# A change to a kernel

A Trainium2 kernel in raw Bass. Each change is traced through the code before it is run; then its result is given, and at the end why.

## The inputs

From the reference program:

~~~python
kernel_name = 'mk_xattn_ffn_d2_seqx_r8_4cc5ed'
~~~

The reference program's inputs, by name, type and shape:

~~~text
x: float32 [32, 128, 128]
ctx_1024: float32 [32, 128, 128]
mask_BxSxS2_ik1: int32 [32, 128, 128]
L0_xattn_Wq: float32 [128, 128]
L0_xattn_Wk: float32 [128, 128]
L0_xattn_Wv: float32 [128, 128]
L0_xattn_Wo: float32 [128, 128]
L0_ffn_W1: float32 [512, 128]
L0_ffn_b1: float32 [512]
L0_ffn_W2: float32 [128, 512]
L0_ffn_b2: float32 [128]
L1_xattn_Wq: float32 [128, 128]
L1_xattn_bq: float32 [128]
L1_xattn_Wk: float32 [32, 128]
L1_xattn_bk: float32 [32]
L1_xattn_Wv: float32 [32, 128]
L1_xattn_bv: float32 [32]
L1_xattn_Wo: float32 [128, 128]
L1_xattn_bo: float32 [128]
L1_xattn_ln_g: float32 [128]
L1_xattn_ln_b: float32 [128]
L1_ffn_wg_red: float32 [16, 128]
L1_ffn_wg: float32 [8, 16]
L1_ffn_w1: float32 [8, 128, 512]
L1_ffn_b1: float32 [8, 512]
L1_ffn_w2: float32 [8, 512, 128]
L1_ffn_b2: float32 [8, 128]
~~~

## The kernel

This version passes the check below. Parts that the changes do not touch are left out, as marked.

~~~python
from contextlib import ExitStack
from functools import partial
import numpy as np
import concourse.bass as bass
from concourse import mybir
ALU = mybir.AluOpType
ACT = mybir.ActivationFunctionType
AX = mybir.AxisListType
F32 = mybir.dt.float32
BF16 = mybir.dt.bfloat16
F16 = mybir.dt.float16
I32 = mybir.dt.int32
B, S, D = 32, 128, 128
HEADS, DK = 16, 8
KV1 = 4
FF = 512
FC = FF // 128
EXPERTS, GATE = 8, 16
QUARTERS = 4
HQ = HEADS // QUARTERS
PAIR = 2 * S
PAIRS = B // 2
BODY = 6
AHEAD = 8
START = -4
EARLY = 8
NB = (B - AHEAD) // BODY
QSLOT = (0, 0, 1, 0, 1, 2)
KSLOT = (0, 1, 0, 2, 1, 0)
SLOTS = len(QSLOT)
FIRST_SLOTS, LAST_SLOTS = (0, 2), (1, 4, 3, 5)
ONES = float(np.uint32(0x3F803F80).view(np.float32))
STRIDE = 8
MAXROW = SLOTS
TILE = 64
VW = DK + 1
VCOL = 32
KV = 2 * KV1 * DK
GROUPS1 = B // 4
HALF = VCOL // 2
GROUPS_AT = {2: -2, 3: 3, 4: 6, 5: 9, 6: 12}
GROUPS = ((0, 2), (2, 8), (8, 16), (16, 20), (20, 24), (24, 28), (28, 32))
SCALE = float(1.0 / np.sqrt(np.float32(DK)))
MASKED = -float(2.0 ** 100)
LN_EPS = 1e-5
RW = 2 * D + 4
SCORE_AT, TOKEN_AT = 2 * D, 2 * D + 1
TOKENS = B * S
BLOCKS = B + EXPERTS - 1
DUMMIES = BLOCKS - B
REGION = TOKENS + 128
TURNS = 3
SLOTS_OF_P = 3
UNITS = ((0, 6), (6, 12), (12, 18), (18, 22), (22, 26), (26, 28), (28, 30), (30, 32))
UNIT_AT = {end + 3: n for n, (_, end) in enumerate(UNITS)}
SPREAD, HALF_SPREAD = 3, 4
PICKED_AT = {at + (2 if n < SPREAD else 1 if n < HALF_SPREAD else 0): n for at, n in UNIT_AT.items()}
MOST = max(end - lo for lo, end in UNITS)
LAST = B + 6
BIG_ROUND = 12582912.0
def build(nc, a, out):
    ctx = ExitStack()
    with ctx:
        def sb(name, shape, dt=F32):
            return ctx.enter_context(nc.sbuf_tensor(name, shape, dt))
        sems = {}
        def sem(name):
            if name not in sems:
                sems[name] = ctx.enter_context(nc.semaphore(name))
            return sems[name]
        def count(value):
            return max(value, 0) if isinstance(value, int) else value
        SCORE = ctx.enter_context(nc.psum_tensor("score", [128, 2, 512], F32))
        SCORET = ctx.enter_context(nc.psum_tensor("scoreT", [128, 2, 512], F32))
        bank = [SCORE[:, 0, :], SCORE[:, 1, :], SCORET[:, 0, :], SCORET[:, 1, :]]
        bank += [ctx.enter_context(nc.psum_tensor(f"bank{i}", [128, 512], F32)) for i in range(4, 8)]
        PVOUT = bank[4]
        MAXT = bank[7][:, 264:328].bitcast(BF16)
        XNT, VAL = bank[5][:, 0:PAIR], bank[5][:, PAIR:PAIR + D + KV]
        HEADED = bank[4][:, PAIR:PAIR + HEADS * HALF]
        QK = bank[6]
        OUTT, OUTP, OUTX = bank[7][:, 0:128], bank[7][:, 136:264], bank[6][:, 272:408]
        SUMS, FOLD = bank[7][:, 328:330], bank[7][:, 376:512]
        RANKS = bank[7][:, 376:376 + MOST * EXPERTS]
        BASE = bank[6][:, PAIR:PAIR + 2 * EXPERTS]
        XR = sb("XR", [128, B, RW])
        X = XR[:, :, D:2 * D]
        LX = XR[:, :, D - EXPERTS:2 * D]
        LOGITS = XR[:, :, D - EXPERTS:D]
        MASK = XR[:].bitcast(BF16)[:, :, 0:S]
        eye = sb("eye", [128, 128])
        eyeb = sb("eyeb", [128, 128], BF16)
        ones = sb("ones", [128, 128])
        warm = sb("warm", [128, 1])
        negI = sb("negI", [128, 128], BF16)
        upper = sb("upper", [128, 128], BF16)
        cosT = sb("cosT", [128, 128])
        sinT = sb("sinT", [128, 128])
        W0 = sb("W0", [128, 5, 128])
        WV = sb("WV", [128, D + KV])
        W1Q = sb("W1Q", [128, 128])
        W1X = sb("W1X", [128, EXPERTS + 128])
        W1OT = sb("W1OT", [128, 128])
        W1G = sb("W1G", [128, EXPERTS + 128])
        lnb = sb("lnb", [128, 128])
        bob = sb("bob", [128, 128])
        bias1 = sb("bias1", [128, EXPERTS + 128])
        Wcp = sb("Wcp", [128, EXPERTS])
        Wc = sb("Wc", [128, EXPERTS])
        cols = sb("cols", [128, 8])
        rowsb = sb("rowsb", [128, 3, 128])
        F1 = sb("F1", [128, FF])
        F1b = sb("F1b", [128, FC])
        F2 = sb("F2", [128, FC, 128])
        WGR = sb("WGR", [GATE, 128])
        wgr = sb("wgr", [EXPERTS, GATE])
        ME = sb("ME", [128, EXPERTS, FF + FC + D])
        M2 = sb("M2", [128, EXPERTS, FC, 128])
        adj = M2[:].bitcast(I32).rearrange("p e c n -> p (e c) n")
        rank = sb("rank", [128, EXPERTS])
        ctxT = [sb(f"ctxT{i}", [128, PAIR]) for i in range(3)]
        xst = sb("xst", [128, B, 6])
        xmv = sb("xmv", [128, B, 2])
        xrs = sb("xrs", [128, B])
# ... lines 125 to 127 left out
        xsh = sb("xsh", [128, B])
# ... lines 129 to 199 left out
        before = sb("before", [128, 128], F16)
# ... lines 201 to 268 left out
        def body_steps(step, first, end, before=None):
# ... lines 270 to 301 left out
        def _(sp):
# ... lines 303 to 414 left out
            for s in range(BODY):
                lo, end = BODY * s, min(BODY * s + BODY, B)
                sp.wait_ge(sem("mask_made"), end // 2)
                for to, at in ((0, TILE), (TILE, 0)):
                    sp.dma_start(SWAPPED[to:to + TILE, s, 0:end - lo, :], MASK[at:at + TILE, lo:end, :]).then_inc(sem("mask_swapped"), 16)
# ... lines 420 to 446 left out
        def _(pe):
# ... lines 448 to 452 left out
            def attention(L, folds={}):
# ... lines 454 to 461 left out
                        pe.wait_ge(sem("xn_ready"), 2 * (p + P0) + 2)
# ... lines 463 to 470 left out
                        mm.then_inc(sem("xn_transposed"), 1)
# ... lines 472 to 497 left out
                def project_k(k, half):
                    p, b = pair(k), turn(k)
                    if is_pair(p):
# ... lines 501 to 504 left out
                        at = SCORE[:, 0, :] if isinstance(p, int) and p == 0 else QK
                        mm = nc.tensor.matmul(at[:, half * PAIR:(half + 1) * PAIR], W0[:, 2 + half, :], ctxT[b][:],
# ... lines 507 to 527 left out
                def masks_of_scoresT(t):
                    for c in range(2):
                        for r in range(2):
                            at = r ^ c
                            rows_ = (MASK[:, t, :], swapped(t))[c][halves(r), :]
                            nc.tensor.matmul(SCORET[:, r, :].rearrange("p (h q) -> p h q", h=HQ)[:, :, halves(at)], rows_,
# ... lines 534 to 584 left out
                def pv(t, half, k):
# ... lines 586 to 595 left out
                    for r in range(2):
                        c = half * 2 + r
                        for i in range(HQ):
                            at = (packed_head(c, i) if L == 0 else c) * VCOL - r * HALF
                            mm = nc.tensor.matmul(PVOUT[VCOL * i:VCOL * (i + 1), half * 128:(half + 1) * 128],
                                                  Vc[:, k % BODY, at:at + VCOL],
# ... lines 602 to 824 left out
        def _(act):
            act.wait_ge(sem("ones_set"), 1)
            nc.scalar.activation(warm[:], ones[:, 0:1], ACT.Exp).then_inc(sem("warm"), 1)
            def attention(L):
# ... lines 829 to 832 left out
                        act.wait_ge(sem("xn_transposed"), p + P0 + 1)
# ... lines 834 to 863 left out
                def exps(t, half, k):
                    if is_batch(t):
# ... lines 866 to 869 left out
                        at = 2 * p_slot(L, k, half)
                        nc.scalar.activation(P32[:, at:at + 2, :], SCORET[:], ACT.Exp, scale=SCALE).then_inc(sem("exp_done"), 1)
# ... lines 872 to 888 left out
                def normalise(k, tiles):
                    p = pair(k)
                    if is_pair(p):
                        if L == 0:
                            group = next(g for g, (_, end) in enumerate(GROUPS) if 2 * p < end)
                            act.wait_ge(sem("shifted0"), 2 * group + 2)
                        else:
                            act.wait_ge(sem("shifted1"), p + 1)
                        act.wait_ge(sem("xn_transposed"), count(p + P0))
                        for i in tiles:
                            x = X[:, 2 * p + i, :] if isinstance(p, int) else X[:, bass.ds(p * 2 + i, 1), :].rearrange("p o d -> p (o d)")
                            at = slice(2 * p + i, 2 * p + i + 1) if isinstance(p, int) else bass.ds(p * 2 + i, 1)
                            nc.scalar.activation(xn[:, i, :], x, ACT.Identity, bias=xsh[:, at], scale=xrs[:, at]
                                                 ).then_inc(sem("xn_ready"), 1)
                def gate_exp(tile):
                    n = unit_of(tile)
                    at = slice(tile, tile + 1)
                    act.wait_ge(sem("m_shifted"), n + 1)
                    act.wait_ge(sem("logits_centred"), n + 1)
                    nc.scalar.activation(ex[:, tile - UNITS[n][0], :], lg[:, tile - UNITS[n][0], :], ACT.Exp, scale=mrstd[:, at]
                                         ).then_inc(sem("gate_exp"), 1)
                def normalise_out(tile):
                    n = unit_of(tile)
                    at = slice(tile, tile + 1)
                    act.wait_ge(sem("m_shifted"), n + 1)
                    act.wait_ge(sem("logits_centred"), n + 1)
                    nc.scalar.activation(XR[:, tile, 0:D], X[:, tile, :], ACT.Identity, bias=mshift[:, at], scale=mrstd[:, at]
# ... lines 916 to 1035 left out
        def _(pool):
# ... lines 1037 to 1051 left out
            def x_shift(name, tiles, n, index):
                nc.gpsimd.tensor_tensor(xsd[:, tiles], xmv[:, tiles, 1], powers[:, 5:6].broadcast_to([128, n]), ALU.add
                                        ).then_inc(sem(name + "_rstd"), 1)
                pool.wait_ge(sem(name + "_rstd"), 3 * index + 1)
                nc.gpsimd.tensor_tensor(xrs[:, tiles], xsd[:, tiles], powers[:, 0:1].broadcast_to([128, n]), ALU.pow
                                        ).then_inc(sem(name + "_rstd"), 1)
                pool.wait_ge(sem(name + "_rstd"), 3 * index + 2)
                nc.gpsimd.tensor_tensor(xsh[:, tiles], xmv[:, tiles, 0], xrs[:, tiles], ALU.mult).then_inc(sem(name + "_rstd"), 1)
                pool.wait_ge(sem(name + "_rstd"), 3 * index + 3)
                nc.gpsimd.tensor_tensor(xsh[:, tiles], zero[:, 0:n], xsh[:, tiles], ALU.subtract).then_inc(sem(name), 2)
# ... lines 1062 to 1064 left out
            def x_group(g):
                lo, end = GROUPS[g]
                pool.wait_ge(sem("x0_stats"), 2 * end)
                x_shift("shifted0", slice(lo, end), end - lo, g)
            def x_rstd(g):
                lo, end = GROUPS[g]
                tiles, n = slice(lo, end), end - lo
                pool.wait_ge(sem("x0_stats"), 2 * end)
                nc.gpsimd.tensor_tensor(xsd[:, tiles], xmv[:, tiles, 1], powers[:, 5:6].broadcast_to([128, n]), ALU.add
                                        ).then_inc(sem("shifted0_rstd"), 1)
                pool.wait_ge(sem("shifted0_rstd"), 2 * g + 3)
                nc.gpsimd.tensor_tensor(xrs[:, tiles], xsd[:, tiles], powers[:, 0:1].broadcast_to([128, n]), ALU.pow
                                        ).then_inc(sem("shifted0_rstd"), 1)
            def attention(L):
# ... lines 1079 to 1087 left out
                        nc.gpsimd.tensor_tensor(full[which][:], rotA[which], rotB[which], ALU.add).then_inc(sem(f"{nm}_full"), 1)
                def cut(k, which):
                    p = pair(k)
                    if is_pair(p) and not by_vector(p, which):
                        nm = "qk"[which]
                        pc = pieces[turn(k)][:, 3 * which:3 * which + 3, :]
                        h, f, r = pc[:, 0, :], full[which][:], rest[which][:]
                        pool.wait_ge(sem(f"{nm}_high"), p + P0 + 1)
                        nc.gpsimd.tensor_tensor(pc[:, 1, :], f, h, ALU.subtract).then_inc(sem(f"{nm}_pieces"), 1)
                        nc.gpsimd.tensor_tensor(r, f, h, ALU.subtract).then_inc(sem(f"{nm}_pieces"), 1)
                        pool.wait_ge(sem(f"{nm}_pieces"), 3 * (p + P0) + 2)
                        nc.gpsimd.tensor_tensor(pc[:, 2, :], r, pc[:, 1, :], ALU.subtract).then_inc(sem(f"{nm}_pieces"), 1)
                def split_max(t, k):
                    if is_batch(t):
                        nm = negmax[:, k % 2]
                        pool.wait_ge(sem("maxima"), 2 * (t + T0) + 2)
                        pool.wait_ge(sem("negmax_transposed"), count(t + T0))
                        nc.gpsimd.tensor_tensor(negp[:, :, 0, :], nm, zero[:, 0:HEADS].rearrange("p (r h) -> p r h", r=2), ALU.add).then_inc(sem("negmax_split"), 1)
                        pool.wait_ge(sem("negmax_split"), 4 * (t + T0) + 1)
                        nc.gpsimd.tensor_tensor(negrest[:], nm, negp[:, :, 0, :], ALU.subtract).then_inc(sem("negmax_split"), 1)
                        nc.gpsimd.tensor_tensor(negp[:, :, 1, :], nm, negp[:, :, 0, :], ALU.subtract).then_inc(sem("negmax_split"), 1)
                        pool.wait_ge(sem("negmax_split"), 4 * (t + T0) + 3)
                        nc.gpsimd.tensor_tensor(negp[:, :, 2, :], negrest[:], negp[:, :, 1, :], ALU.subtract).then_inc(sem("negmax_split"), 1)
                def out_rstd(u):
                    if is_pair(u):
                        tiles = slice(2 * u % BODY, 2 * u % BODY + 2)
                        pool.wait_ge(sem("out_norm1"), 8 * u + 8)
                        pool.wait_ge(sem("attn_added"), count(2 * u + 2 + B - BODY))
                        nc.gpsimd.tensor_tensor(orstd[:, tiles], omv[:, tiles, 1], powers[:, 5:7], ALU.add).then_inc(sem("out_rstd"), 1)
                        pool.wait_ge(sem("out_rstd"), 2 * u + 1)
                        nc.gpsimd.tensor_tensor(orstd[:, tiles], orstd[:, tiles], powers[:, 0:2], ALU.pow).then_inc(sem("out_rstd"), 1)
                def add_bias(k):
                    p = pair(k)
                    if is_pair(p):
                        pool.wait_ge(sem("xn_ready"), 2 * (p + P0) + 2)
                        pool.wait_ge(sem("base_read"), p + 1)
                        x = LX[:, 2 * p:2 * p + 2, :]
                        nc.gpsimd.tensor_tensor(x, x, bias1[:].unsqueeze(1).broadcast_to([128, 2, EXPERTS + 128]), ALU.add
                                                ).then_inc(sem("x_biased"), 1)
                def own_values(k):
                    p, j = pair(k), k % BODY
                    if is_pair(p):
                        v = Vc[:, j:j + 2, 0:KV1 * VCOL].rearrange("p b (h e) -> p b h e", e=VCOL)[:, :, :, 0:DK]
                        bias = rowsb[:, 0, 0:KV1 * DK].rearrange("p (h d) -> p h d", d=DK).unsqueeze(1).broadcast_to([128, 2, KV1, DK])
                        pool.wait_ge(sem("kv_ready"), B)
                        pool.wait_ge(sem("pv_done"), max(2 * B, 4 * (p + P0) - 8))
                        nc.gpsimd.tensor_tensor(v, KVT[:, 1, 2 * p:2 * p + 2, :].rearrange("p b (h d) -> p b h d", d=DK), bias, ALU.add
                                                ).then_inc(sem("v1_ready"), 1)
                def mean_rstd(n):
                    tiles = slice(*UNITS[n])
                    m = UNITS[n][1] - UNITS[n][0]
                    rs = mrstd[:, tiles]
                    pool.wait_ge(sem("m_aggregated"), UNITS[n][1])
                    nc.gpsimd.tensor_tensor(rs, mmv[:, tiles, 1], powers[:, 5:6].broadcast_to([128, m]), ALU.add).then_inc(sem("m_rstd"), 1)
                    pool.wait_ge(sem("m_rstd"), 2 * n + 1)
                    nc.gpsimd.tensor_tensor(rs, rs, powers[:, 0:1].broadcast_to([128, m]), ALU.pow).then_inc(sem("m_rstd"), 1)
                def scattered_at(t):
                    late = {27: (13, 14), 28: (15, 16), 29: (17, 18), 30: (19, 20), 31: (21, 22), 32: (23, 24, 25), 33: (26, 27), 35: (28, 29),
                            37: (30, 31)}
                    return late.get(t, (t - 14,) if t < 27 else ())
                def scatter(t):
                    if is_batch(t):
                        n = unit_of(t)
                        pool.wait_ge(sem("slots_ready"), n + 1)
                        pool.wait_ge(sem("scored"), n + 1)
                        pool.wait_ge(sem("m_normal"), t + 1)
                        nc.gpsimd.indirect_dma_start(out=rows_d, out_offset=bass.IndirectOffsetOnAxis(ap=sloti[:, t:t + 1], axis=0),
                                                     in_=XR[:, t, :], in_offset=None).then_inc(sem("scattered"), 16)
                def step(t, j):
                    split_max(t + 1, j + 1)
                    if L and j % 2 == 1:
                        out_rstd((t - 3) // 2)
                    elif L:
                        cut(j + 4, 0)
                    elif j % 2 == 0:
                        cut(j + 4, 1)
                    else:
                        cut(j + 5, 0)
                    if L == 0:
                        if j % 2 == 0:
                            whole(j + 6, 0)
                        else:
                            whole(j + 5, 1)
                        for g, at in GROUPS_AT.items():
                            if t == at:
                                x_rstd(g)
                    if L:
                        if j % 2 == 1:
                            own_values(j + 3)
                            add_bias(j + 3)
                        if t in UNIT_AT:
                            mean_rstd(UNIT_AT[t])
                        for i in scattered_at(t):
                            scatter(i)
                return step
            step = attention(0)
            for i in range(2):
                nc.gpsimd.memset(stack[i][:].bitcast(F32)[:, :, 0, :], 0.0).then_inc(sem("stacks_cleared"), 1)
            x_group(0)
            x_group(1)
            for t in range(-AHEAD, START):
                run(step, t)
            early = attention(1)
            def ffn_rstd(p, b):
                if is_pair(p):
                    rstd_of("f_xn_ready", p, 2, fmv[:, b], frstd[:, b], 2)
            def ffn_bias(p):
                if is_pair(p):
                    pool.wait_ge(sem("f_xn_ready"), 2 * p + 2)
                    x = X[:, 2 * p:2 * p + 2, :] if isinstance(p, int) else X[:, bass.ds(p * 2, 2), :]
                    nc.gpsimd.tensor_tensor(x, x, rowsb[:, 2:3, :].broadcast_to([128, 2, 128]), ALU.add).then_inc(sem("f_biased"), 1)
            def fill_rot():
                pool.wait_ge(sem("q_full"), PAIRS)
                pool.wait_ge(sem("k_full"), PAIRS)
                nc.gpsimd.memset(rot[:], ONES).then_inc(sem("rot_filled"), 1)
            def low_keys(n):
                at = slice(n * 512, (n + 1) * 512)
                pool.wait_ge(sem("k1_pieces"), 2 * n + 2)
                nc.gpsimd.tensor_tensor(k1pieces[:, 2, at], k1rest, k1pieces[:, 1, at], ALU.subtract).then_inc(sem("k1_low"), 1)
            def ffn_step(p, b):
                ffn_rstd(p + 4, b)
                ffn_bias(p + 2)
                if p in (4, 5):
                    low_keys(p - 4)
                run_early(early, p)
                if b == 1:
                    pool.wait_ge(sem("x1_stats"), 4 * p + 4)
                    x_shift("shifted1", slice(2 * p - 2, 2 * p + 2), 4, p // 2)
                    x_deviation(slice(2 * p - 2, 2 * p + 2), p // 2)
            def gate_norm():
                pool.wait_ge(sem("gate_unit"), 2)
                nc.gpsimd.tensor_tensor(wgn[:, 1:2], wgn[:, 0:1], powers[0:EXPERTS, 4:5], ALU.pow).then_inc(sem("gate_norm"), 1)
            body_steps(step, START, B + 3, {B - 7: gate_norm,
                                            B - 3: partial(ffn_rstd, 0, 0), B - 2: partial(ffn_rstd, 1, 1),
                                            B - 1: partial(ffn_rstd, 2, 0), B + 1: partial(ffn_rstd, 3, 1)})
            pool.wait_ge(sem("weights_loaded"), LOADED)
            pool.wait_ge(sem("ln_folded"), 3)
            ffn_bias(0)
            ffn_bias(1)
            fill_rot()
            every_pair(ffn_step)
            pool.wait_ge(sem("tokens_numbered"), 1)
            body_steps(early, EARLY - AHEAD, LAST)
            def step(j, r, turn):
                pool.wait_ge(sem("b_y_ready"), count(j + 1))
                pool.sem_inc(sem("going_out"), 1)
                at_ = by[r].bitcast(I32)[:, D:D + 1]
                nc.gpsimd.indirect_dma_start(out=out, out_offset=bass.IndirectOffsetOnAxis(ap=at_, axis=0),
                                             in_=by[r][:, 0:D], in_offset=None).then_inc(sem(f"gone_out{r}"), 16)
            every_block(step, 0, BLOCKS)
            for r in range(TURNS):
                pool.wait_ge(sem(f"gone_out{r}"), 16 * (BLOCKS // TURNS))
        @block.vector
        def _(dve):
            nc.vector.memset(ones[:], 1.0).then_inc(sem("ones_set"), 1)
            nc.vector.memset(XR[:, :, SCORE_AT:RW], 0.0).then_inc(sem("tails_cleared"), 1)
            nc.vector.memset(onesh[:], 1.0).then_inc(sem("ones_set"), 1)
            nc.vector.memset(first[:], 0.0).then_inc(sem("ones_set"), 1)
            nc.vector.memset(negp[:], 0.0).then_inc(sem("ones_set"), 1)
            heads = Vc[:].rearrange("p b (h e) -> p (b h) e", e=VCOL)
            nc.vector.memset(heads[:, :, DK + 1:VCOL], 0.0).then_inc(sem("ones_set"), 1)
            nc.vector.memset(heads[:, :, DK], 1.0).then_inc(sem("ones_set"), 1)
            dve.wait_ge(sem("ones_set"), 6)
            nc.vector.memset(first[0:1, 2, EXPERTS:EXPERTS + 1], -128.0 * B).then_inc(sem("ones_set"), 1)
            dve.wait_ge(sem("ones_set"), 7)
            def norm_stats(name, index, n, src, st_, mv_):
                for i in range(n):
                    nc.vector.bn_stats(st_[:, i, :], src(i)).then_inc(sem(name + "_stats"), 1)
                dve.wait_ge(sem(name + "_stats"), index * 2 * n + n)
# ... lines 1257 to 1264 left out
            def attention(L, folds={}, gaps={}):
# ... lines 1266 to 1272 left out
                def rotate(k, which):
# ... lines 1274 to 1280 left out
                    at = SCORE[:, 0, :] if first_k else QK
                    for tab, dst, off in ((cosT, rotA, 0), (sinT, rotB, PAIR)):
                        ins = nc.vector.tensor_tensor(
                            dst[which].rearrange("p (b s) -> p b s", b=2),
                            at[:, off:off + PAIR].rearrange("p (b s) -> p b s", b=2),
# ... lines 1286 to 1330 left out
                            x = X[:, t, :] if isinstance(t, int) else X[:, bass.ds(t, 1), :].rearrange("p o d -> p (o d)")
                            nc.vector.tensor_tensor(x, x, OUTP, ALU.add).then_inc(sem("attn_added"), 1)
                        else:
                            if k % 2 == 0 and is_pair(pair(k + 8)):
                                dve.wait_ge(sem("q_full"), pair(k + 8) + P0 + 1)
                            dve.wait_ge(sem("x_biased"), pair_of(t, k) + 1)
                            dve.wait_ge(sem("out_rstd"), 2 * (t // 2) + 2)
                            nc.vector.scalar_tensor_tensor(LX[:, t, :], OUTX, orstd[:, k % BODY:k % BODY + 1], LX[:, t, :], ALU.mult, ALU.add
                                                           ).then_inc(sem("attn_added"), 1)
                def base_values(k):
                    p = pair(k)
                    if is_pair(p):
                        tiles = slice(2 * p, 2 * p + 2)
                        dve.wait_ge(sem("q_projected"), p + P0 + 1)
                        dve.wait_ge(sem("q_full"), p + P0 + 1)
                        dve.wait_ge(sem("x_deviated"), p + 1)
                        nc.vector.tensor_tensor(LOGITS[:, tiles, :], BASE.rearrange("p (t e) -> p t e", e=EXPERTS),
                                                xsd[:, tiles].unsqueeze(2).broadcast_to([128, 2, EXPERTS]), ALU.mult).then_inc(sem("base_read"), 1)
                def tile_stats(t):
                    if is_batch(t):
                        dve.wait_ge(sem("attn_added"), t + T0 + 1)
                        nc.vector.bn_stats(mstats[:, t, :], X[:, t, :]).then_inc(sem("m_stats"), 1)
                def aggregate(t):
                    if is_batch(t):
                        dve.wait_ge(sem("m_stats"), t + 1)
                        nc.vector.bn_aggr(mmv[:, t, :], mstats[:, t, :]).then_inc(sem("m_aggregated"), 1)
                def unit(n):
                    lo, end = UNITS[n]
                    return slice(lo, end), end - lo
                def per(n):
                    return [128, unit(n)[1], EXPERTS]
                def ranked(n):
                    return rank[:].unsqueeze(1).broadcast_to(per(n))
                def centre(n):
                    tiles, m = unit(n)
                    dve.wait_ge(sem("attn_added"), UNITS[n][1] + T0)
                    nc.vector.tensor_reduce(top[:, 0, tiles], LOGITS[:, tiles, :], AX.X, ALU.max, negate=True).then_inc(sem("topped"), 1)
                    dve.wait_ge(sem("topped"), 3 * n + 1)
                    nc.vector.tensor_tensor(lg[:, 0:m], LOGITS[:, tiles, :], top[:, 0, tiles].unsqueeze(2).broadcast_to(per(n)), ALU.add
                                            ).then_inc(sem("logits_centred"), 1)
                def best(n):
                    _, m = unit(n)
                    dve.wait_ge(sem("logits_centred"), n + 1)
                    nc.vector.scalar_tensor_tensor(cand[:, 0:m], lg[:, 0:m], 0.0, ranked(n), ALU.is_ge, ALU.mult).then_inc(sem("topped"), 1)
                def pick(n):
                    tiles, m = unit(n)
                    dve.wait_ge(sem("topped"), 3 * n + 2)
                    nc.vector.tensor_reduce(top[:, 1, tiles], cand[:, 0:m], AX.X, ALU.max).then_inc(sem("topped"), 1)
                    dve.wait_ge(sem("topped"), 3 * n + 3)
                    nc.vector.tensor_tensor(chosen[:, 0:m], ranked(n), top[:, 1, tiles].unsqueeze(2).broadcast_to(per(n)), ALU.is_equal
                                            ).then_inc(sem("chosen_ready"), 1)
                def read_ranks(n):
                    _, m = unit(n)
                    dve.wait_ge(sem("ranked"), n + 1)
                    nc.vector.tensor_tensor(product[:, 0:m], RANKS[:, 0:m * EXPERTS].rearrange("p (t e) -> p t e", e=EXPERTS), chosen[:, 0:m],
                                            ALU.mult).then_inc(sem("ranks_read"), 1)
                def count_chosen(n):
                    _, m = unit(n)
                    with nc.allow_low_precision("counts are exact"):
                        nc.vector.tensor_reduce(both[:], chosen[:, 0:m].rearrange("p t e -> p e t"), AX.X, ALU.add).then_inc(sem("summed"), 1)
                def slots_of(n):
                    tiles, m = unit(n)
                    dve.wait_ge(sem("ranks_read"), n + 2)
                    with nc.allow_low_precision("row numbers are exact"):
                        nc.vector.tensor_reduce(sloti[:, tiles], product[:, 0:m], AX.X, ALU.add).then_inc(sem("slots_ready"), 1)
                    dve.wait_ge(sem("summed"), 2 * n + 1)
                    nc.vector.tensor_tensor(sums[:], sums[:], both[:], ALU.add).then_inc(sem("summed"), 1)
                def mean_shift(n):
                    tiles, _ = unit(n)
                    dve.wait_ge(sem("m_rstd"), 2 * n + 2)
                    nc.vector.scalar_tensor_tensor(mshift[:, tiles], mmv[:, tiles, 0], -1.0, mrstd[:, tiles], ALU.mult, ALU.mult
                                                   ).then_inc(sem("m_shifted"), 1)
                def score(n):
                    tiles, m = unit(n)
                    dve.wait_ge(sem("gate_exp"), UNITS[n][1])
                    nc.vector.tensor_reduce(top[:, 2, tiles], ex[:, 0:m], AX.X, ALU.add).then_inc(sem("gate_summed"), 1)
                    dve.wait_ge(sem("gate_summed"), n + 1)
                    nc.vector.reciprocal(XR[:, tiles, SCORE_AT], top[:, 2, tiles]).then_inc(sem("scored"), 1)
                def scored_first(t):
                    return UNIT_AT.get(t - 2) if t > 30 else None
                def scored_last(t):
# ... lines 1412 to 1418 stand in the diff
                        rotate(j + 6, 0)
                    else:
                        rotate(j + 5, 1)
                    if isinstance(t, int) and t in gaps:
                        gaps[t]()
                    maxima(t + 2, 1, j + 2)
                    denominators(t - 1)
                    norm_out(t - 1)
                    if isinstance(t, int) and t in folds:
                        dve.wait_ge(sem("out_projected"), t - 1)
                        folds[t]()
                    add_out(t - 2, j - 2)
                def at_front(t):
                    for at, n in UNIT_AT.items():
                        if n < SPREAD:
                            if t == at + 3:
                                read_ranks(n)
                        elif t == at + (2 if n < HALF_SPREAD else 1):
                            read_ranks(n)
                            count_chosen(n)
                            slots_of(n)
                def in_gap(t):
                    for at, n in UNIT_AT.items():
                        if t == at:
                            centre(n)
                        if t == at + (1 if n < HALF_SPREAD else 0):
                            best(n)
                        if t == at + (2 if n < SPREAD else 1 if n < HALF_SPREAD else 0):
                            pick(n)
                        if n < SPREAD and t == at + 3:
                            count_chosen(n)
                        if n < SPREAD and t == at + 4:
                            slots_of(n)
                        if t == at + 1:
                            mean_shift(n)
                def step1(t, j):
                    at_front(t)
                    if scored_first(t) is not None:
                        score(scored_first(t))
                    maxima(t + 2, 0, j + 2)
                    add_out(t - 3, j - 3)
                    aggregate(t - 4)
                    tile_stats(t - 3)
                    if j % 2 == 1:
                        base_values(j + 5)
                    in_gap(t)
                    maxima(t + 2, 1, j + 2)
                    denominators(t - 1)
                    norm_out(t - 1)
                    out_stats(t - 1, j - 1)
                    if scored_last(t) is not None:
                        score(scored_last(t))
                step = (step0, step1)[L]
                return step
            def ffn(early):
                def x_of(p):
                    if isinstance(p, int):
                        return lambda i: X[:, 2 * p + i, :]
                    return lambda i: X[:, bass.ds(p * 2 + i, 1), :].rearrange("p o d -> p (o d)")
                def stats_of(p, b):
                    if is_pair(p):
                        norm_stats("f_xn_ready", p, 2, x_of(p), fstats[:, b], fmv[:, b])
                def normalise(p, b):
                    if is_pair(p):
                        dve.wait_ge(sem("f_transposed"), count(p - 1))
                        norm_apply("f_xn_ready", p, 2, x_of(p), fmv[:, b], frstd[:, b], lambda i: fxn[:, b, i, :])
                def add(p):
                    dve.wait_ge(sem("f_biased"), p + 1)
                    for h in range(2):
                        dve.wait_ge(sem("f_down"), 2 * p + h + 1)
                        x = x_of(p)(h)
                        nc.vector.tensor_tensor(x, x, f_result(p, h), ALU.add).then_inc(sem("f_added"), 1)
                def x_stats(p):
                    dve.wait_ge(sem("f_added"), 2 * p + 2)
                    for t in range(2 * p, 2 * p + 2):
                        nc.vector.bn_stats(xst[:, t, :], X[:, t, :]).then_inc(sem("x1_stats"), 1)
                    dve.wait_ge(sem("x1_stats"), 4 * p + 2)
                    for t in range(2 * p, 2 * p + 2):
                        nc.vector.bn_aggr(xmv[:, t, :], xst[:, t, :]).then_inc(sem("x1_stats"), 1)
                def step(p, b):
                    if p < PAIRS - 1:
# ... lines 1500 to 1510 left out
                def cut_keys(n):
                    at = slice(n * 512, (n + 1) * 512)
                    dve.wait_ge(sem("k1_high"), n + 1)
                    dve.wait_ge(sem("k1_low"), n)
                    for dst in (k1pieces[:, 1, at], k1rest):
                        nc.vector.tensor_tensor(dst, k1full[:, n, :], k1pieces[:, 0, at], ALU.subtract).then_inc(sem("k1_pieces"), 1)
# ... lines 1517 to 1601 left out
            def x_shift(g):
                lo, end = GROUPS[g]
                dve.wait_ge(sem("shifted0_rstd"), 2 * g + 4)
                nc.vector.scalar_tensor_tensor(xsh[:, lo:end], xmv[:, lo:end, 0], -1.0, xrs[:, lo:end], ALU.mult, ALU.mult
                                               ).then_inc(sem("shifted0"), 2)
# ... lines 1607 to 1721 left out
def kernel(**inputs):
# ... lines 1723 to 1725 left out
    g = {k: np.asarray(v) for k, v in inputs.items()}
# ... lines 1727 to 1762 left out
    for name, v in arrays.items():
# ... lines 1764 to 1770 left out
~~~

## The check

Each version is built for the chip and then run in the instruction-level simulator with its race detector on. The run must end, and the outputs must be finite and agree with the reference within bounds. A version can fail by a data race, a semaphore race, a deadlock, NaN or inf, wrong values, a read of memory that it has not written, or a refusal by the build. The simulator fills memory that was never written with NaN and refuses most reads of bytes that still belong to an earlier tile.

## Change 1, to the kernel above

~~~diff
--- before.py
+++ after.py
@@ -1412,7 +1412,7 @@
                     return UNIT_AT.get(t - 3) if t <= 28 else None
                 def step0(t, j):
                     for g, at in GROUPS_AT.items():
-                        if t == at + 1:
+                        if t == (at + 1 if t < 0 else at + 2):
                             x_shift(g)
                     maxima(t + 2, 0, j + 2)
                     if j % 2 == 0:
~~~

### Trace

1. The diff has one hunk, in the Vector engine's `step0`, the step of layer 0. `if t == at + 1` becomes `if t == (at + 1 if t < 0 else at + 2)`, guarding `x_shift(g)`. That call reads `xmv` and `xrs`, writes `xsh[:, lo:end]`, waits on `shifted0_rstd` and adds 2 to `shifted0`. No shape, bank or operand changes.

2. Trips at which each group fires, with `GROUPS_AT = {2: -2, 3: 3, 4: 6, 5: 9, 6: 12}`. Before: t = -1, 4, 7, 10, 13, once each. After: groups 3 to 6 have positive `at`, so they fire at t = 5, 8, 11, 14, once each. For group 2, t = -1 gives `t < 0`, target -2+1 = -1, a match. At t = 0 the condition takes the other arm, target -2+2 = 0, a match again. The choice is made on `t`, not on `at`, so group 2 fires twice.

3. Do the second call's waits block it? `dve.wait_ge(sem("shifted0_rstd"), 2 * g + 4)` is 8 for g = 2. Pool's `x_group(0)` and `x_group(1)` add 3 each, 6 in all, and `x_rstd(2)` adds two more, 8. The wait was already met at t = -1, so the second call passes at once. No hang arises here.

4. Semaphore values. Pool's two groups bring `shifted0` to 4. The first Vector call brings 6, the duplicate 8, then groups 3 to 6 bring 10, 12, 14, 16. ACT waits `act.wait_ge(sem("shifted0"), 2 * group + 2)`: 6 for group 2, 8 for group 3, up to 14 for group 6. The wait of 8 for group 3 is now met by the duplicate of group 2, and 14 for group 6 by group 5's increment. Every later group's guard therefore opens one increment early.

5. What does the duplicate write? `GROUPS[2]` is (8, 16), so it rewrites `xsh[:, 8:16]` with the same product, -mean times `xrs`. Inputs are unchanged for layer 0 at that point, so the values are identical; a wrong value from this write alone is not the concern. The concern is a reader at the same time.

6. Reader: ACT `normalise` for pair 4 uses `bias=xsh[:, at]` with `at` 8 and 9. Its waits are `shifted0 >= 6` and `xn_transposed >= 4`. The first is met by the write at t = -1. The second is PE's transpose of pair 3, which says nothing of the Vector write at t = 0. Neither orders the read after the duplicate.

7. Could something order the read before the duplicate? `x_shift` sits at the head of `step0`, before `maxima(2, ...)` and `rotate(6, 0)`, and its one wait is on Pool's `shifted0_rstd`. Earlier Vector steps handle rotations up to pair 2 or 3, which do not need pair 4's normalised rows. So no printed wait puts the pair 4 read first.

8. Could ACT be held behind the Vector step at t = 0 by another chain? Scores' maxima run ahead: `maxima(t + 2, ...)`, so batch 0's maxima were made at t = -2 and batch 1's at t = -1. ACT's exponentials of batch 0's first half need no Vector work issued after the duplicate. ACT's step body, with the exact trip of `normalise`, is left out; the lookahead `AHEAD = 8` suggests pair 4 near t = 0. The Trainium skill states that engines run in parallel and synchronise only through semaphores, so the read and the rewrite of `xsh[:, 8:9]` are unordered.

9. Later groups: `xsh[:, 16:20]`, written at t = 5, is guarded by a wait of 8 already met since t = 0. Transitive ordering through maxima and exponentials may still cover pair 8, whose read comes several trips later; the omitted ACT lines decide that. It is a second possible unordered read. Deferring groups 3 to 6 by one trip would itself leave a lead over their first readers, so the deferral alone closes.

10. Other outcomes: nothing waits for an exact `shifted0` value and layer 1 uses `shifted1`, so the surplus 2 blocks nobody. After Pool's first four, all increments come from the Vector queue, so the counter itself is not contended by a new engine. The build meets only an already legal instruction, repeated.

11. Forecast: the first fault is the duplicated `x_shift(2)` at t = 0 rewriting `xsh[:, 8:16]` while ACT may read it for pair 4 under a wait already satisfied. A race detector should report that as a data race, with the weakened guards of groups 3 to 6 behind it.

Verdict before the run: it fails with a data race (chance of passing: 6 in 100).

### Result

The version failed with a data race.

~~~text
RaceCondition: Single-core race (core 0)
WRITE(xsh) without proper synchronization with prior op READ(xsh) which is Activation instruction #29, but this WRITE is only synchronized with Activation instructions through #23.
Prior Instruction I-8436 : ACT Activation wait:S[xn_transposed]>=4 out=[dt.float32@xn_set:[[256, 128], [1, 128]]] in=[dt.float32@XR_set+2208:[[8320, 128], [1, 128]], dt.float32@xsh_set+8:[[32, 128], [1, 1]], dt.float32@xrs_set+8:[[32, 128], [1, 1]], 0] func=ActivationFunctionType.Identity  update:S[xn_ready]++1
Current Instruction I-12637 : DVE TensorScalarPtr out=[dt.float32@xsh_set+8:[[32, 128], [1, 8]]] in=[dt.float32@xmv_set+16:[[64, 128], [2, 8]], -1, dt.float32@xrs_set+8:[[32, 128], [1, 8]]] op0=AluOpType.mult reverse0=False op1=AluOpType.mult reverse1=False apply_transpose=False is_tensor_scalar_addr=False is_scalar_tensor_tensor=True is_tensor_tensor_scan=False negate_second_output=False  update:S[shifted0]+=2
~~~

## Trying a fix

Steps 2 and 6 found this fault. The WRITE is the duplicate `x_shift(2)` at t = 0, on eight columns of `xsh`; the READ is ACT's `normalise` of pair 4, tile 8, behind `xn_transposed` >= 4. The repair must choose the arm by `at`, so that group 2 fires once and groups 3 to 6 stay deferred.

~~~diff
--- before.py
+++ after.py
@@ -1413,5 +1413,5 @@
                 def step0(t, j):
                     for g, at in GROUPS_AT.items():
-                        if t == (at + 1 if t < 0 else at + 2):
+                        if t == (at + 1 if at < 0 else at + 2):
                             x_shift(g)
                     maxima(t + 2, 0, j + 2)
~~~

Group 2 then fires only at t = -1 and groups 3 to 6 at 5, 8, 11 and 14, so `shifted0` again reaches 6, 8, 10, 12, 14 with one write each and every ACT guard counts its own group. The remaining risk is a cycle if ACT needs group 3 for pair 8 before the Vector step at t = 5 is reached. Pair 8 is likely normalised several trips ahead of batch 16, near t = 8, which leaves room. Chance of passing: 88 in 100.

The patched version passed the check.

The run confirms that one `x_shift` per group passes and that groups 3 to 6 can stay deferred to 5, 8, 11 and 14; the patched version was not run on a chip. The patch cures the fault by removing the second write, adds no wait and gives up no part of the change. The placing of pair 8 near t = 8 in the try was a guess at left-out lines.

## Why change 1 failed

The rule comes from the message: a write must be synchronized with an earlier read of the same bytes. Vector waits for nothing that follows ACT's read before its second write. Before the change, `t == at + 1` held at one trip for each of groups 2 to 6, so each of their slices of `xsh` was written once for layer 0, and the counted wait on `shifted0` placed its readers after that write.

On a chip the named rewrite stores the same product, so that pair alone should not alter values. The surplus 2 on `shifted0` also opens the guards of groups 3 to 6 early, which could admit stale shifts; whether other waits cover that is not printed and not run.

The trace in hindsight. The forecast was right. Step 2 decided it by running both arms at t = -1 and t = 0, and step 6 named the very read in the message. Steps 7 and 8 rested partly on left-out lines, and "suggests pair 4 near t = 0" was a guess; the message settles that the read is not ordered before the write. Step 9's "the deferral alone closes" was asserted without a count; the patched version keeps trips 5, 8, 11 and 14 and passes, which supports it. The second fault of steps 4 and 9, early guards for groups 3 to 6, was not reported, and the patched version lacks it because group 2 fires once.

To carry over. When a schedule test gains a conditional on the current trip, evaluate both arms for every table entry near the boundary and count the matches; a duplicate can rewrite a buffer whose readers are already released, and it can let a counting semaphore run ahead.
